# A change to a kernel

A Trainium2 kernel in Tile for eight cores. Each change is traced through the code before it is run; then its result is given, and at the end why.

## The inputs

From the reference program:

~~~python
kernel_name = 'mk_xattn_ffn_d1_seqx_r8_0e5efb'
~~~

The reference program's inputs, by name, type and shape, before any split over the cores:

~~~text
x: bfloat16 [16, 128, 256]
ctx_2048: bfloat16 [16, 128, 256]
mask_Bx1x2048_fk1: bfloat16 [16, 1, 256]
L0_xattn_Wq: bfloat16 [128, 128]
L0_xattn_bq: bfloat16 [128]
L0_xattn_Wk: bfloat16 [128, 128]
L0_xattn_bk: bfloat16 [128]
L0_xattn_Wv: bfloat16 [128, 128]
L0_xattn_bv: bfloat16 [128]
L0_ffn_w_norm: bfloat16 [256]
L0_ffn_w_gv: bfloat16 [2048, 256]
L0_ffn_w_out: bfloat16 [256, 1024]
~~~

## The kernel

This version passes the check below.

~~~python
import math
import concourse.bass as bass
import concourse.tile as tile
from concourse import mybir
from concourse.masks import make_identity
BF = mybir.dt.bfloat16
F16 = mybir.dt.float16
F32 = mybir.dt.float32
ALU = mybir.AluOpType
ACTF = mybir.ActivationFunctionType
AX = mybir.AxisListType
CORES = ("core_a", "core_b", "hbm")
ALL = [list(range(8))]
EPS = 1e-5
MAGIC = 1536.0
ISQ = 1.0 / math.sqrt(8.0)
def input_shard_spec():
    return {
        "x": (CORES, None, None),
        "ctx_2048": (CORES, None, None),
        "mask_Bx1x2048_fk1": (CORES, None, None),
        "L0_ffn_w_gv": (CORES, None),
        "L0_ffn_w_out": (None, CORES),
    }
def kernel(tc, ins, outs):
    nc = tc.nc
    out = outs[0]
    et = mybir.EngineType
    order = {et.PE, et.DVE, et.Activation, et.Pool, et.SP}
    with (
        tc.manual_schedule(engines=order),
        tc.sbuf_pool(name="const", bufs=1) as cp,
        tc.sbuf_pool(name="work", bufs=2) as wp,
        tc.sbuf_pool(name="exps", bufs=6) as ep,
        tc.psum_pool(name="pbig", bufs=2) as pb,
        tc.psum_pool(name="pmm", bufs=4) as pm,
    ):
        x_sb = cp.tile([128, 2, 256], BF, name="x_sb")
        c_sb = cp.tile([128, 2, 256], BF, name="c_sb")
        wq = cp.tile([128, 128], BF, name="wq")
        wk = cp.tile([128, 128], BF, name="wk")
        wv = cp.tile([128, 128], BF, name="wv")
        bq = cp.tile([128, 1], BF, name="bq")
        bk = cp.tile([128, 1], BF, name="bk")
        bv = cp.tile([1, 128], BF, name="bv")
        ms = cp.tile([128, 4], BF, name="ms")
        mrow = cp.tile([1, 2, 256], BF, name="mrow")
        wn = cp.tile([128, 256], BF, name="wn")
        wgv = cp.tile([128, 2, 256], BF, name="wgv")
        wo = cp.tile([128, 2, 128], BF, name="wo")
        x_in = ins["x"][:, :, :].rearrange("b c t -> c b t")
        c_in = ins["ctx_2048"][:, :, :].rearrange("b c t -> c b t")
        nc.sync.dma_start(out=x_sb[:, 0, :], in_=x_in[:, 0, :])
        nc.scalar.dma_start(out=wq[:], in_=ins["L0_xattn_Wq"][:, :])
        nc.sync.dma_start(out=wk[:], in_=ins["L0_xattn_Wk"][:, :])
        nc.scalar.dma_start(out=c_sb[:, 0, :], in_=c_in[:, 0, :])
        nc.sync.dma_start(out=wgv[:], in_=ins["L0_ffn_w_gv"][:, :].rearrange("(k p) d -> p k d", p=128))
        nc.sync.dma_start(out=wo[:], in_=ins["L0_ffn_w_out"][:, :].rearrange("(k p) h -> p k h", p=128))
        nc.sync.dma_start(out=wv[:], in_=ins["L0_xattn_Wv"][:, :])
        nc.sync.dma_start(out=c_sb[:, 1, :], in_=c_in[:, 1, :])
        nc.sync.dma_start(out=ms[:], in_=ins["mask_Bx1x2048_fk1"][:, 0, :].rearrange("b (k p) -> p (b k)", p=128))
        nc.sync.dma_start(out=x_sb[:, 1, :], in_=x_in[:, 1, :])
        nc.sync.dma_start(out=wn[:], in_=ins["L0_ffn_w_norm"][:].partition_broadcast(128))
        nc.sync.dma_start(out=bv[:], in_=ins["L0_xattn_bv"][:].rearrange("(o p) -> o p", o=1))
        nc.sync.dma_start(out=mrow[:], in_=ins["mask_Bx1x2048_fk1"][:, :, :].rearrange("b o t -> o b t"))
        ident = cp.tile([128, 128], BF, name="ident")
        make_identity(nc, ident[:])
        nc.gpsimd.dma_start(out=bq[:], in_=ins["L0_xattn_bq"][:].rearrange("(p o) -> p o", o=1))
        nc.gpsimd.dma_start(out=bk[:], in_=ins["L0_xattn_bk"][:].rearrange("(p o) -> p o", o=1))
        pw = cp.tile([128, 4], F32, name="pw")
        nc.vector.memset(pw[:], -0.5)
        nc.vector.memset(pw[:, 1:2], 0.5)
        ones = cp.tile([128, 128], F32, name="ones")
        nc.vector.memset(ones[:], 2.0 ** -19)
        magic = cp.tile([128, 1], F32, name="magic")
        nc.vector.memset(magic[:], MAGIC)
        nmagic = cp.tile([128, 1], F32, name="nmagic")
        nc.vector.memset(nmagic[:], -MAGIC)
        kg = cp.tile([128, 2, 4, 256], F16, name="kg")
        wu = pb.tile([128, 512], F32, name="wu", tag="big")
        def warm(n, lhs=ident):
            for _ in range(n):
                nc.tensor.matmul(wu[:, 0:128], lhs[:], lhs[:], start=True, stop=True)
        ident16 = cp.tile([128, 128], F16, name="ident16")
        nc.vector.tensor_copy(ident16[:], ident[:])
        mjf = cp.tile([128, 4], F32, name="mjf")
        nc.vector.reduce_sum(mjf[:], ident[:].rearrange("p (g j d) -> p j g d", g=4, j=4), axis=AX.XY)
        nc.vector.memset(kg[:, 0], 0.0)
        st = cp.tile([128, 2, 6], F32, name="st")
        mv = cp.tile([128, 2, 2], F32, name="mv")
        vps = cp.tile([128, 2], F32, name="vps")
        rst = cp.tile([128, 2], F32, name="rst")
        xn = cp.tile([128, 2, 256], F16, name="xn")
        wqT = cp.tile([128, 128], BF, name="wqT")
        wkT = cp.tile([128, 128], BF, name="wkT")
        wvT = cp.tile([128, 128], BF, name="wvT")
        def flip(w, wt, eng):
            pt = pm.tile([128, 128], BF, name="pt", tag="mm")
            nc.tensor.transpose(pt[:], w[:], ident[:])
            if eng is nc.scalar:
                eng.copy(wt[:], pt[:])
            else:
                eng.tensor_copy(wt[:], pt[:])
        kf = cp.tile([128, 256], F16, name="kf")
        qm = cp.tile([128, 2, 4, 256], F16, name="qm")
        q_sb = cp.tile([128, 256], F16, name="q_sb")
        v_sb = cp.tile([128, 4, 16, 9], F16, name="v_sb")
        bq32 = cp.tile([128, 1], F32, name="bq32")
        bqj = cp.tile([128, 4], F32, name="bqj")
        bk32 = cp.tile([128, 1], F32, name="bk32")
        ms32 = cp.tile([128, 4], F32, name="ms32")
        dm = cp.tile([128, 4, 128], F16, name="dm")
        wall = cp.tile([128, 8, 512], BF, name="wall")
        wall2 = cp.tile([128, 8, 256], BF, name="wall2")
        mw = cp.tile([128, 2], F32, name="mw")
        mwe = cp.tile([128, 1], F32, name="mwe")
        wnf = cp.tile([128, 256], F32, name="wnf")
        wraw = cp.tile([128, 768], BF, name="wraw")
        wsum = cp.tile([128, 2], F32, name="wsum")
        wsall = cp.tile([128, 8, 2], F32, name="wsall")
        junk = cp.tile([128, 512], BF, name="junk")
        def k_mm(b):
            pk = pm.tile([128, 256], F32, name="pk", tag="mm")
            nc.tensor.matmul(pk[:], wkT[:], c_sb[:, b, :], start=True, stop=True)
            return pk
        def q_mm(b):
            pq = pm.tile([128, 256], F32, name="pq", tag="mm")
            nc.tensor.matmul(pq[:], wqT[:], xn[:, b, :], start=True, stop=True)
            return pq
        def gather(dst, src):
            with tc.collective(replica_groups=ALL, shared_outs=[dst], sems=1) as cc:
                (recv,) = cc.sems
                n = cc.remote_dma_broadcast_einops(dst, src, remote_sem=recv, repeat="R p f -> S p R f")
                cc.wait_inc(recv, n, acquire=[dst])
        def vprep_mm():
            pv = pm.tile([128, 4, 128], F32, name="pv", tag="mm")
            for i in range(4):
                nc.tensor.matmul(pv[:, i, :], c_sb[:, i // 2, (i % 2) * 128 : (i % 2) * 128 + 128], wvT[:], start=True, stop=True)
            return pv
        def vprep_ev(pv):
            nc.vector.tensor_tensor(
                v_sb[:, :, :, 0:8], pv[:].rearrange("p i (h d) -> p i h d", h=16),
                ms32[:].unsqueeze(2).unsqueeze(3).broadcast_to([128, 4, 16, 8]), ALU.mult)
            nc.vector.tensor_copy(v_sb[:, :, :, 8], ms32[:].unsqueeze(2).broadcast_to([128, 4, 16]))
        def w_flip():
            pw6 = pm.tile([128, 6, 128], BF, name="pw6", tag="mm")
            for d in range(2):
                for k in range(2):
                    nc.tensor.transpose(pw6[:, 2 * d + k, :], wgv[:, k, d * 128 : d * 128 + 128], ident[:])
            for k in range(2):
                nc.tensor.transpose(pw6[:, 4 + k, :], wo[:, k, :], ident[:])
            nc.vector.tensor_copy(wraw[:], pw6[:].rearrange("p a b -> p (a b)"))
        thr = cp.tile([128, 2], F32, name="thr")
        nthr = cp.tile([128, 2], F32, name="nthr")
        wneg = cp.tile([128, 768], BF, name="wneg")
        wqt = cp.tile([128, 768], BF, name="wqt")
        def w_mean():
            pws = pm.tile([128, 16], F32, name="pws", tag="mm")
            nc.tensor.matmul(pws[:], ones[:], wsall[:].rearrange("p r f -> p (r f)"), start=True, stop=True)
            tot = cp.tile([128, 2], F32, name="tot")
            nc.vector.reduce_sum(tot[:], pws[:].rearrange("p (r f) -> p f r", f=2), axis=AX.X)
            nc.vector.tensor_scalar(tot[:, 1:2], tot[:, 1:2], 2.0, None, ALU.mult)
            nc.vector.tensor_scalar(nthr[:], tot[:], EPS, -0.5, ALU.max, ALU.mult)
            nc.vector.tensor_scalar(thr[:], tot[:], EPS, 0.5, ALU.max, ALU.mult)
            nc.vector.tensor_scalar(mw[:], tot[:], EPS, None, ALU.max)
            nc.vector.tensor_scalar(mwe[:], tot[:, 0:1], EPS, EPS, ALU.max, ALU.mult)
        def w_quant(i):
            lo, hi = ((0, 512), (512, 768))[i]
            nc.vector.tensor_scalar(wneg[:, lo:hi], wraw[:, lo:hi], nthr[:, i : i + 1], -1.0, ALU.is_lt, ALU.mult)
            nc.vector.scalar_tensor_tensor(wqt[:, lo:hi], wraw[:, lo:hi], thr[:, i : i + 1], wneg[:, lo:hi], ALU.is_gt, ALU.add)
            gather((wall, wall2)[i][:], wqt[:, lo:hi])
        o_all = [cp.tile([128, 8, 256], BF, name=f"o_all{b}") for b in range(2)]
        x1s = {}
        pos = {}
        es = {}
        def pv_mm(b, jp, gp):
            if b not in pos:
                pos[b] = pm.tile([128, 2, 16, 9], F32, name="po", tag="mm")
            po = pos[b]
            for gi in range(2):
                for ji in range(2):
                    h = 4 * (2 * gp + gi) + 2 * jp + ji
                    for t in range(2):
                        for k in range(2):
                            nc.tensor.matmul(
                                po[:, t, h, :], es[b, jp, gp, k][:, gi, ji, t * 128 : t * 128 + 128],
                                v_sb[:, 2 * b + k, h, :], start=(k == 0), stop=(k == 1))
        def x_add(b):
            px = pm.tile([128, 256], F32, name="px", tag="mm")
            x1s[b] = px
            nc.tensor.matmul(px[:], ident[:], x_sb[:, b, :], start=True, stop=False)
            nc.tensor.matmul(px[:], bv[:], mrow[:, b, :], start=False, stop=False)
        def finish_attn(b):
            po = pos[b]
            rden = wp.tile([128, 2, 16], F32, name="rden")
            nc.vector.reciprocal(rden[:], po[:, :, :, 8])
            at = wp.tile([128, 2, 128], F16, name="at")
            nc.vector.tensor_tensor(
                at[:].rearrange("p t (h d) -> p t h d", h=16), po[:, :, :, 0:8],
                rden[:].unsqueeze(3).broadcast_to([128, 2, 16, 8]), ALU.mult)
            ats[b] = at
        def x1_mm(b):
            for t in range(2):
                nc.tensor.matmul(x1s[b][:, t * 128 : t * 128 + 128], ats[b][:, t, :], dm[:, 2 * b + t, :], start=False, stop=(t == 1))
        ats = {}
        class Ffn:
            def __init__(self, b):
                self.b, self.p, self.g = b, {}, {}
            def t(self, shape, name, dt=F32):
                return wp.tile(shape, dt, name=name)
            def stats(self):
                px = x1s[self.b]
                st2 = self.t([128, 6], "st2")
                self.mv2 = self.t([128, 2], "mv2")
                nc.vector.bn_stats(st2[:], px[:])
                nc.vector.bn_aggr(self.mv2[:], st2[:])
                self.z = self.t([128, 2], "z")
                nc.vector.tensor_scalar(self.z[:, 0:1], self.mv2[:, 1:2], 1.0 + EPS, EPS * EPS, ALU.mult, ALU.add)
                self.si = self.t([128, 1], "si")
                nc.gpsimd.tensor_tensor(self.si[:], self.z[:, 0:1], pw[:, 1:2], ALU.pow)
                self.xw = self.t([128, 256], "xw")
                nc.vector.scalar_tensor_tensor(self.xw[:], px[:], self.mv2[:, 0:1], wnf[:], ALU.subtract, ALU.mult)
                self.mx = self.t([128, 1], "mx")
                nc.vector.tensor_reduce(self.mx[:], self.xw[:], axis=AX.X, op=ALU.max, apply_absolute_value=True)
            def quant_dve(self):
                self.mh = self.t([128, 1], "mh")
                nc.vector.tensor_scalar(self.mh[:], self.mx[:], self.si[:], 1.0 / 127.0, ALU.max, ALU.mult)
                ch = self.t([128, 1], "ch")
                nc.vector.reciprocal(ch[:], self.mh[:])
                q16 = self.t([128, 2, 128], "q16", F16)
                nc.vector.tensor_scalar(q16[:].rearrange("p a b -> p (a b)"), self.xw[:], ch[:], MAGIC, ALU.mult, ALU.add)
                self.q16 = q16
            def quant_pe(self):
                q16 = self.q16
                self.pqt = pm.tile([128, 2, 128], F16, name="pqt", tag="mm")
                for d in range(2):
                    nc.tensor.transpose(self.pqt[:, d, :], q16[:, d, :], ident16[:])
            def flip(self):
                self.qT = self.t([128, 2, 128], "qT", BF)
                nc.vector.tensor_scalar(self.qT[:], self.pqt[:], MAGIC, None, ALU.subtract)
            def scales(self):
                s = self.t([128, 1], "s")
                nc.vector.reciprocal(s[:], self.si[:])
                nc.vector.tensor_scalar(self.z[:, 1:2], self.mv2[:, 1:2], EPS, None, ALU.add)
                self.rs = self.t([128, 1], "rs")
                nc.gpsimd.tensor_tensor(self.rs[:], self.z[:, 1:2], pw[:, 0:1], ALU.pow)
                sw = self.t([128, 1], "sw")
                nc.vector.tensor_scalar(sw[:], s[:], mwe[:], None, ALU.mult)
                self.a = self.t([128, 1], "a")
                nc.vector.tensor_scalar(self.a[:], self.mh[:], sw[:], None, ALU.mult)
            def scales2(self):
                fs = self.a
                rfs = self.t([128, 1], "rfs")
                nc.vector.reciprocal(rfs[:], fs[:])
                self.hm = self.t([128, 1], "hm")
                nc.vector.tensor_scalar(self.hm[:], fs[:], mw[:, 1:2], None, ALU.mult)
                self.fu = self.t([128, 1], "fu")
                nc.vector.tensor_scalar(self.fu[:], rfs[:], EPS, None, ALU.mult)
            def base_(self, eng):
                px = x1s[self.b]
                r1 = self.t([128, 1], "r1")
                nc.vector.tensor_scalar(r1[:], self.rs[:], 1.0, None, ALU.add)
                nm = self.t([128, 1], "nm")
                nc.vector.scalar_tensor_tensor(nm[:], self.mv2[:, 0:1], -1.0, self.rs[:], ALU.mult, ALU.mult)
                self.base = self.t([128, 256], "base")
                if eng is nc.scalar:
                    nc.scalar.activation(self.base[:], px[:], ACTF.Identity, bias=nm[:], scale=r1[:])
                else:
                    nc.vector.tensor_scalar(self.base[:], px[:], r1[:], nm[:], ALU.mult, ALU.add)
            def gv(self, n):
                if n == 0:
                    self.u = self.t([128, 2, 512], "u")
                    self.mu2 = self.t([128, 2], "mu2")
                pgv = pb.tile([128, 2, 512], F32, name="pgv", tag="big")
                self.p[n] = pgv[:, 0, :], pgv[:, 1, :]
                for dst, r0 in zip(self.p[n], (4 + 2 * n, 2 * n)):
                    for d in range(2):
                        nc.tensor.matmul(
                            dst.rearrange("p (r o) -> p r o", r=2), self.qT[:, d, :],
                            wall[:, r0 : r0 + 2, d * 256 : d * 256 + 256], start=(d == 0), stop=(d == 1))
            def silu(self, n):
                self.g[n] = self.t([128, 512], f"g{n}")
                nc.scalar.activation(self.g[n][:], self.p[n][0], ACTF.Silu, scale=self.a[:])
            def gate(self, n):
                nc.vector.tensor_tensor(self.u[:, n, :], self.g[n][:], self.p[n][1], ALU.mult)
            def umax(self, n):
                nc.vector.tensor_reduce(self.mu2[:, n : n + 1], self.u[:, n, :], axis=AX.X, op=ALU.max, apply_absolute_value=True)
            def uscale(self):
                mu = self.t([128, 1], "mu")
                nc.vector.tensor_scalar(mu[:], self.mu2[:, 0:1], self.mu2[:, 1:2], self.fu[:], ALU.max, ALU.max)
                self.muc = self.t([128, 1], "muc")
                nc.vector.tensor_scalar(self.muc[:], mu[:], 1.0 / 127.0, None, ALU.mult)
                self.cu = self.t([128, 1], "cu")
                nc.vector.reciprocal(self.cu[:], self.muc[:])
            def uquant(self, n, eng):
                if n == 0:
                    self.u16 = self.t([128, 2, 512], "u16", F16)
                if eng is nc.scalar:
                    nc.scalar.activation(self.u16[:, n, :], self.u[:, n, :], ACTF.Identity, bias=magic[:], scale=self.cu[:])
                else:
                    nc.vector.tensor_scalar(self.u16[:, n, :], self.u[:, n, :], self.cu[:], MAGIC, ALU.mult, ALU.add)
            def uflip(self, n, eng):
                if n == 0:
                    self.uT = self.t([128, 8, 128], "uT", BF)
                    self.sf = self.t([128, 1], "sf")
                put = pm.tile([128, 4, 128], F16, name="put", tag="mm")
                for i in range(4):
                    nc.tensor.transpose(put[:, i, :], self.u16[:, n, i * 128 : i * 128 + 128], ident16[:])
                if eng is nc.scalar:
                    nc.scalar.activation(self.uT[:, 4 * n : 4 * n + 4], put[:], ACTF.Identity, bias=nmagic[:], scale=1.0)
                else:
                    nc.vector.tensor_scalar(self.uT[:, 4 * n : 4 * n + 4], put[:], MAGIC, None, ALU.subtract)
            def final(self):
                pf = pm.tile([128, 256], F32, name="pf", tag="mm")
                nc.vector.tensor_scalar(self.sf[:], self.muc[:], self.hm[:], None, ALU.mult)
                for n in range(8):
                    nc.tensor.matmul(pf[:], self.uT[:, n, :], wall2[:, n, :], start=(n == 0), stop=(n == 7))
                ob = self.t([128, 256], "ob", BF)
                nc.vector.scalar_tensor_tensor(ob[:], pf[:], self.sf[:], self.base[:], ALU.mult, ALU.add)
                oa = o_all[self.b]
                gather(oa[:], ob[:])
                nc.sync.dma_start(out=out[:, :, :].rearrange("(r b) c t -> b c r t", b=2)[self.b], in_=oa[:])
        def unit(b, jp, gp, k):
            ps = pb.tile([128, 2, 2, 256], F32, name="ps", tag="big")
            for gi in range(2):
                nc.tensor.matmul(
                    ps[:, gi], kg[:, b, 2 * gp + gi, k * 128 : k * 128 + 128],
                    qm[:, b, 2 * jp : 2 * jp + 2, :], start=True, stop=True)
            e = ep.tile([128, 2, 2, 256], BF, name="e", tag="e")
            nc.scalar.activation(e[:], ps[:], ACTF.Exp, scale=ISQ)
            es[b, jp, gp, k] = e
        def ln_stats(b):
            nc.vector.bn_stats(st[:, b, :], x_sb[:, b, :])
            nc.vector.bn_aggr(mv[:, b, :], st[:, b, :])
            nc.vector.tensor_scalar(vps[:, b : b + 1], mv[:, b, 1:2], EPS, None, ALU.add)
            nc.gpsimd.tensor_tensor(rst[:, b : b + 1], vps[:, b : b + 1], pw[:, 0:1], ALU.pow)
        ln_stats(0)
        nc.vector.tensor_copy(bk32[:], bk[:])
        nc.vector.tensor_copy(bq32[:], bq[:])
        nc.gpsimd.tensor_tensor(bqj[:], mjf[:], bq32[:].broadcast_to([128, 4]), ALU.mult)
        warm(20)
        flip(wq, wqT, nc.scalar)
        warm(1)
        flip(wk, wkT, nc.scalar)
        warm(3)
        pk = k_mm(0)
        pk2 = k_mm(0)
        nc.vector.tensor_scalar(xn[:, 0, :], x_sb[:, 0, :], mv[:, 0, 0:1], rst[:, 0:1], ALU.subtract, ALU.mult)
        pq, pq2 = q_mm(0), q_mm(0)
        def k_group(g, eng):
            r = slice(32 * g, 32 * g + 32)
            if eng is nc.scalar:
                eng.activation(kg[r, 0, g, :], pk2[r, :], ACTF.Identity, bias=bk32[r, :], scale=1.0)
            else:
                eng.tensor_scalar(kg[r, 0, g, :], pk[r, :], bk32[r, :], None, ALU.add)
        k_group(0, nc.scalar)
        k_group(1, nc.vector)
        nc.vector.tensor_scalar(qm[:, 0, 0, :], pq[:], bq32[:], mjf[:, 0:1], ALU.add, ALU.mult)
        nc.scalar.activation(qm[:, 0, 1, :], pq2[:], ACTF.Identity, bias=bqj[:, 1:2], scale=mjf[:, 1:2])
        nc.scalar.activation(
            junk[:], wgv[:].rearrange("p a b -> p (a b)"), ACTF.Abs, accum_out=wsum[:, 0:1])
        nc.vector.tensor_reduce(wsum[:, 1:2], wo[:].rearrange("p a b -> p (a b)"), axis=AX.X, op=ALU.add, apply_absolute_value=True)
        gather(wsall[:], wsum[:])
        warm(5)
        flip(wv, wvT, nc.vector)
        k_group(2, nc.vector)
        k_group(3, nc.vector)
        unit(0, 0, 0, 0)
        unit(0, 0, 0, 1)
        pv = vprep_mm()
        nc.gpsimd.memset(kg[:, 1], 0.0)
        for j in (2, 3):
            nc.vector.tensor_scalar(qm[:, 0, j, :], pq[:], bq32[:], mjf[:, j : j + 1], ALU.add, ALU.mult)
        nc.vector.tensor_copy(ms32[:], ms[:])
        vprep_ev(pv)
        ln_stats(1)
        unit(0, 0, 1, 0)
        w_flip()
        pk1 = k_mm(1)
        for i in range(2):
            nc.gpsimd.tensor_scalar(dm[:, i, :], ident16[:], ms32[:, i : i + 1], None, ALU.mult)
        nc.gpsimd.tensor_scalar(wnf[:], wn[:], 1.0 / EPS, None, ALU.mult)
        nc.vector.tensor_scalar(kf[:], pk1[:], bk32[:], None, ALU.add)
        for g in range(4):
            r = slice(32 * g, 32 * g + 32)
            nc.gpsimd.tensor_copy(kg[r, 1, g, :], kf[r, :])
        nc.vector.tensor_scalar(xn[:, 1, :], x_sb[:, 1, :], mv[:, 1, 0:1], rst[:, 1:2], ALU.subtract, ALU.mult)
        unit(0, 0, 1, 1)
        pv_mm(0, 0, 0)
        w_mean()
        w_quant(0)
        unit(0, 1, 0, 0)
        pq1 = q_mm(1)
        unit(0, 1, 0, 1)
        pv_mm(0, 0, 1)
        nc.vector.tensor_scalar(q_sb[:], pq1[:], bq32[:], None, ALU.add)
        for j in range(4):
            nc.vector.tensor_scalar(qm[:, 1, j, :], q_sb[:], mjf[:, j : j + 1], None, ALU.mult)
        w_quant(1)
        for i in range(2, 4):
            nc.gpsimd.tensor_scalar(dm[:, i, :], ident16[:], ms32[:, i : i + 1], None, ALU.mult)
        unit(0, 1, 1, 0)
        unit(0, 1, 1, 1)
        pv_mm(0, 1, 0)
        unit(1, 0, 0, 0)
        unit(1, 0, 0, 1)
        pv_mm(0, 1, 1)
        x_add(0)
        finish_attn(0)
        unit(1, 0, 1, 0)
        f0, f1 = Ffn(0), Ffn(1)
        unit(1, 0, 1, 1)
        x1_mm(0)
        pv_mm(1, 0, 0)
        f0.stats()
        f0.quant_dve()
        unit(1, 1, 0, 0)
        unit(1, 1, 0, 1)
        pv_mm(1, 0, 1)
        unit(1, 1, 1, 0)
        f0.quant_pe()
        f0.flip()
        f0.scales()
        f0.scales2()
        f0.base_(nc.vector)
        unit(1, 1, 1, 1)
        pv_mm(1, 1, 0)
        x_add(1)
        f0.gv(0)
        f0.silu(0)
        pv_mm(1, 1, 1)
        finish_attn(1)
        x1_mm(1)
        f0.gv(1)
        f0.silu(1)
        f1.stats()
        f1.quant_dve()
        f1.quant_pe()
        f0.gate(0)
        f1.flip()
        f1.scales()
        f0.umax(0)
        f0.gate(1)
        f0.umax(1)
        f1.gv(0)
        f1.silu(0)
        f1.gv(1)
        f1.silu(1)
        f0.uscale()
        f0.uquant(0, nc.scalar)
        f0.uquant(1, nc.scalar)
        f1.gate(0)
        f1.umax(0)
        f1.scales2()
        f1.base_(nc.scalar)
        f0.uflip(0, nc.scalar)
        f0.uflip(1, nc.scalar)
        f1.gate(1)
        f1.umax(1)
        f1.uscale()
        f1.uquant(0, nc.vector)
        f1.uquant(1, nc.scalar)
        f0.final()
        f1.uflip(0, nc.vector)
        f1.uflip(1, nc.scalar)
        f1.final()
~~~

## The check

Each version is built for the chip and then run in the instruction-level simulator with its race detector on. The run must end, and the outputs must be finite and agree with the reference within bounds. A version can fail by a data race, a semaphore race, a deadlock, NaN or inf, wrong values, a read of memory that it has not written, or a refusal by the build. The simulator fills memory that was never written with NaN and refuses most reads of bytes that still belong to an earlier tile. Tile gives a tile its slot at its first write; tiles of one tag take their slots in the order in which the code first writes them, while other ready work may be reordered; a deadlock over slots is found when the kernel is built. The race detector takes semaphore waits and drains, with what follows from them, as order. Queue order serves between TensorE's matmuls and transposes, except in the row-tile case below; on another engine it does not order a compute instruction's write after an earlier compute instruction's read, whatever the distance. It also counts as data races, when nothing orders them, two engines on one PSUM bank and 32-partition quadrant, reads included; two matmuls from different row tiles of one tiling mode into one bank and quadrant; and two Pool instructions in which different Q7 cores both read or both write the same 16 partitions, the cores being counted from each operand's start partition. A wait on an engine's compute instruction covers its earlier compute instructions. Most reads of SBUF or PSUM bytes last written under another tensor's name are refused, padding included.

## Change 1, to the kernel above

~~~diff
--- before.py
+++ after.py
@@ -2,6 +2,8 @@
 import concourse.bass as bass
 import concourse.tile as tile
 from concourse import mybir
+from concourse.libnrt import PhysicalAddress
+from concourse.replica_groups import get_dma_mask_from_physical
 from concourse.masks import make_identity
 BF = mybir.dt.bfloat16
 F16 = mybir.dt.float16
@@ -317,9 +319,7 @@
                     nc.tensor.matmul(pf[:], self.uT[:, n, :], wall2[:, n, :], start=(n == 0), stop=(n == 7))
                 ob = self.t([128, 256], "ob", BF)
                 nc.vector.scalar_tensor_tensor(ob[:], pf[:], self.sf[:], self.base[:], ALU.mult, ALU.add)
-                oa = o_all[self.b]
-                gather(oa[:], ob[:])
-                nc.sync.dma_start(out=out[:, :, :].rearrange("(r b) c t -> b c r t", b=2)[self.b], in_=oa[:])
+                self.ob = ob
         def unit(b, jp, gp, k):
             ps = pb.tile([128, 2, 2, 256], F32, name="ps", tag="big")
             for gi in range(2):
@@ -464,3 +464,18 @@
         f1.uflip(0, nc.vector)
         f1.uflip(1, nc.scalar)
         f1.final()
+        with tc.collective(replica_groups=ALL, shared_outs=[o_all[0][:], o_all[1][:]], sems=2) as cc:
+            for arm in tc.SwitchCoreId([et.Pool], n=128):
+                me = int(arm) % 128
+                chip = [PhysicalAddress.from_phys(me - me % 8 + p, node_id=arm.node_id_4) for p in range(8)]
+                rank = arm.logical % 8
+                (root,) = [pa for pa in chip if pa.to_logical() == arm.logical - rank]
+                for b, f in enumerate((f0, f1)):
+                    cc.remote_dma(
+                        o_all[b][:, rank, :], f.ob[:], remote_sem=cc.sems[b], pid=root.pnc, routing_id=root.rid,
+                        dma_engine_mask=get_dma_mask_from_physical(me, root.phys))
+                    if rank == 0:
+                        n = sum(get_dma_mask_from_physical(pa.phys, me).bit_count() for pa in chip)
+                        cc.wait_inc(cc.sems[b], n, acquire=[o_all[b][:]])
+        for b in range(2):
+            nc.sync.dma_start(out=out[:, :, :].rearrange("(r b) c t -> b c r t", b=2)[b], in_=o_all[b][:])
~~~

### Trace

1. The hunks, in the diff's order.
 - Imports: `PhysicalAddress` and `get_dma_mask_from_physical` are added. No buffer is touched.
 - `Ffn.final`: the `gather(oa[:], ob[:])` and the per-batch store to `out` go, and `self.ob = ob` keeps the `[128, 256]` BF tile.
 - Tail: one `tc.collective` with `shared_outs=[o_all[0][:], o_all[1][:]]` and two semaphores. A Pool switch over 128 core ids sends `f.ob[:]` to `o_all[b][:, rank, :]` of `root`. Only the arm with `rank == 0` waits. Two stores to `out` on the SP queue follow.

2. What the removed block did. `gather` called `cc.remote_dma_broadcast_einops(dst, src, remote_sem=recv, repeat="R p f -> S p R f")`, so each of eight senders wrote its `[128, 256]` slice into `o_all[b]` on each of eight receivers. Then `cc.wait_inc(recv, n, acquire=[dst])` ran on every core. Each core therefore held all eight slices when its `nc.sync.dma_start` read `oa[:]`. The waits that go with the block are two per core, one per batch.

3. Lifetime of `ob`. Is `f0.ob` still intact when sent at the tail? It comes from `wp` with `bufs=2`, under the name `ob`, written once by `f0.final()` and once by `f1.final()`. Those are two tiles in two slots with no third `ob`, so neither is recycled. Each is written by `nc.vector.scalar_tensor_tensor(ob[:], ...)` before the send reads it, under the same tile.

4. Shapes. `o_all[b]` is `[128, 8, 256]` BF; `o_all[b][:, rank, :]` with rank 0, 3 or 7 is `[128, 256]`, as is `f.ob[:]`. Both are SBUF, with partitions in dim 0 only. Rank 7 ends at column 8*256 = 2048, the row's end, so nothing runs out of bounds. The store view `b c r t` matches `[128, 8, 256]`.

5. The switch arms, by hand, supposing for illustration that logical and physical numbers agree. For `me` = 0: `chip` spans 0..7, `rank` = 0, `root` is core 0. It sends batch 0, waits on `cc.sems[0]`, sends batch 1, waits on `cc.sems[1]`. For `me` = 3: `me - me % 8` = 0, `rank` = 3, and `root` is the member whose logical number is `arm.logical - 3`. It sends both batches and waits for nothing. For `me` = 7 the same with rank 7. For `me` = 127 the base is 120 and the root is that chip's rank 0. Only arms of cores that exist run.

6. Could the root's wait between its two sends close a cycle? Root's batch-0 wait needs eight batch-0 sends, its own included, and its own is issued ahead of the wait. Ranks 1 to 7 issue both sends without waiting on root in the printed lines. Batch 1 at root needs root's second send, which is also ahead of its wait. There is no cycle in these lines. The readiness handshake inside `tc.collective` is not printed.

7. Semaphore values. Root waits for `sum(get_dma_mask_from_physical(pa.phys, me).bit_count() for pa in chip)`, and a sender uses `get_dma_mask_from_physical(me, root.phys)`. With sender 3 and root 0 both evaluate the mask for (3, 0), so the count adds one per masked engine per sender. The Trainium skill's DMA page describes one strongly ordered increment per participating engine, landing after that engine's data. Whether the remote form posts exactly that many is decided by unseen lines. Batches use separate semaphores, so increments of batch 1 cannot fill batch 0's count.

8. Order on root. `acquire=[o_all[b][:]]` ties the tiles to the Pool waits, and the SP stores that read `o_all[b]` come after the switch. The reader on root thus has a wait upstream for both batches.

9. Who writes `o_all[b]` on ranks 1 to 7 before the store there? The lines that name it are its allocation, the `remote_dma` destination and the final store. The `remote_dma` takes `pid=root.pnc, routing_id=root.rid`, so on every sender the destination lies in the root's SBUF. For sender 3, slice 3 goes to core 0 and nothing goes to core 3. No sender ever has core 3 as destination. So all 8*256 columns of both `o_all` tiles on cores 1 to 7 stay unwritten.

10. Does the store run there all the same? `nc.sync.dma_start(out=..., in_=o_all[b][:])` stands after the `with`, outside the `SwitchCoreId` arms and without a test on `rank`. All eight cores execute it twice. On core 3 it reads `[128, 2048]` BF values that nothing wrote and copies them to all of that core's `out`. Naming the tiles in `shared_outs` moves no bytes.

11. What do those bytes hold? The `const` pool has `bufs=1` and `o_all0`, `o_all1` have their own names, so no earlier tile's data sits there. Never-written memory holds NaN in the simulator, and a DMA copy carries it to `out`. The refusal for another tensor's bytes does not apply, so the fault surfaces as NaN more readily than as a refused access.

12. Could seven of the eight `out` copies be irrelevant? The printed lines give shard specs for inputs only. `out` is the full `(r b) c t` on each core, and the version above fills it on each. If only the first core's copy counted and a NaN copied by DMA went unremarked, the version would pass. No printed line shows that.

13. Other new accesses. Remote writes into root's slices 0..7 are disjoint per sender, and `o_all` has no earlier reader on any core, so no overwrite conflict appears. No PSUM or matmul line changes.

14. Weighing. Root's path closes through `wait_inc` with `acquire`. The fault met on every schedule is that of step 10: cores 1 to 7 store never-written `o_all`. The forecast is NaN in the outputs of the non-root cores. A refusal of the unwritten read is the nearby alternative, and a pass follows only if nothing but rank 0's copy is examined.

Verdict before the run: it produces NaN or inf (chance of passing: 30 in 100).

### Result

The version read memory that it had not written, or went out of bounds.

~~~text
concourse.bass_interp.WorkerFailure: Worker process crashed during simulation: 2 (exit code 1), 4 (exit code 1), 5 (exit code 1), 7 (exit code 1), 8 (exit code 1)
Worker 2 raised RuntimeError: Attempt to read data for sbuf tensor o_all0_190 (id: 57) accessed memory that's uninitialized
(The other workers' errors are in this exception's `raised`, and on stderr.)
~~~

## Why change 1 failed

Another version passed the same check. Against the failing version:

~~~diff
--- before.py
+++ after.py
@@ -465,7 +465,7 @@
         f1.uflip(1, nc.scalar)
         f1.final()
         with tc.collective(replica_groups=ALL, shared_outs=[o_all[0][:], o_all[1][:]], sems=2) as cc:
-            for arm in tc.SwitchCoreId([et.Pool], n=128):
+            for arm in tc.SwitchCoreId([et.Pool, et.SP], n=128):
                 me = int(arm) % 128
                 chip = [PhysicalAddress.from_phys(me - me % 8 + p, node_id=arm.node_id_4) for p in range(8)]
                 rank = arm.logical % 8
@@ -477,5 +477,4 @@
                     if rank == 0:
                         n = sum(get_dma_mask_from_physical(pa.phys, me).bit_count() for pa in chip)
                         cc.wait_inc(cc.sems[b], n, acquire=[o_all[b][:]])
-        for b in range(2):
-            nc.sync.dma_start(out=out[:, :, :].rearrange("(r b) c t -> b c r t", b=2)[b], in_=o_all[b][:])
+                        nc.sync.dma_start(out=out[:, :, :].rearrange("(r b) c t -> b c r t", b=2)[b], in_=o_all[b][:])
~~~

The final store `nc.sync.dma_start(..., in_=o_all[b][:])` stands after the `with`, outside the arms, so all eight cores run it. The only writer of `o_all[b]` is `cc.remote_dma(o_all[b][:, rank, :], f.ob[:], ..., pid=root.pnc, routing_id=root.rid, ...)`, whose destination is always the root's SBUF. On the other seven cores of the chip no line writes either tile. `shared_outs` moves no bytes.

The batch-0 store comes first, so such a core reads `o_all0` unwritten: "Attempt to read data for sbuf tensor o_all0_190 (id: 57) accessed memory that's uninitialized". Five workers are named. The two non-root ones that are missing were likely stopped by the others' crash.

The rule comes from the check and the message: a DMA's read of never-written SBUF bytes is refused at the read. The broadcast of the kernel above filled `o_all` on every core before its store.

The repair adds `et.SP` to the switch and moves the store under `if rank == 0`, after `cc.wait_inc`. That cures it: only the core whose tiles are filled reads them. On a chip (not run) the old version would copy leftover SBUF bytes into the other seven cores' `out`. Whether anything uses those copies, neither the code nor the Trainium skill says.

The trace in hindsight. The cause was right, but the outcome forecast, NaN in the outputs, was not: the read itself was refused. Steps 9 and 10 decided the cause, though step 9's list of the lines that name `o_all[b]` is incomplete: `shared_outs` and `acquire=` name it too, and neither writes it.

Step 11 is false in "a DMA copy carries it to `out`" and "surfaces as NaN more readily than as a refused access", and step 14 repeats it: the read stopped as uninitialized before any output existed.

Steps 1, 2, 5, 6 and 8 are false on the wait. "Only the arm with `rank == 0` waits", "ran on every core", "waits on `cc.sems[0]`", "the root's wait between its two sends" and "the Pool waits" describe an executed wait, but in this kernel `cc.wait_inc`, without `block_collective=True`, executes nothing and holds no engine. Later accesses of `o_all[b]` wait; in the failing version these are the stores after the switch, and the join pads the other arms up to root's count, so on the other cores that wait brings no data.

Steps 6 and 7 rested on unprinted lines. The passing version keeps the count and both sends, so in the simulator both doubts close. Step 12's doubt closes partly: that version leaves `out` unstored on seven cores.

To carry over. When a broadcast is narrowed to a send towards one root core, check that every later read of the receive buffer is limited to that root, since `shared_outs` writes nothing on the other cores. The simulator refuses a store that reads never-written bytes before any NaN reaches an output.
